# A change to a kernel

A Trainium2 kernel in raw Bass. Each change is traced through the code before it is run; then its result is given, and at the end why.

## The inputs

From the reference program:

~~~python
kernel_name = 'mk_vit_tower_postln_d2_tok_img256_r4_d77a67'
~~~

The reference program's inputs, by name, type and shape:

~~~text
x: float32 [8, 1, 1024, 64]
L0_tok_d_gamma_batched: float32 [1024, 1024]
L0_tok_Wq: float32 [64, 64]
L0_tok_bq: float32 [64]
L0_tok_Wk: float32 [64, 64]
L0_tok_bk: float32 [64]
L0_tok_Wv: float32 [64, 64]
L0_tok_bv: float32 [64]
L0_tok_Wo: float32 [64, 64]
L0_tok_bo: float32 [64]
L0_tok_prelu_a: float32 []
L0_attn_in_proj_w: float32 [256, 64]
L0_attn_conv_w: float32 [128, 1, 4]
L0_attn_conv_b: float32 [128]
L0_attn_sel_w: float32 [48, 128]
L0_attn_dt_w: float32 [128, 16]
L0_attn_dt_b: float32 [128]
L0_attn_A: float32 [128, 16]
L0_attn_D_param: float32 [128]
L0_attn_out_w: float32 [64, 128]
L0_ffn_gate_w: float32 [64, 16]
L0_ffn_gate_b: float32 [16]
L0_ffn_w1: float32 [16, 64, 128]
L0_ffn_w2: float32 [16, 64, 128]
L0_ffn_w3: float32 [16, 128, 64]
L1_attn_w_qkv: float32 [192, 64]
L1_attn_w_proj: float32 [64, 64]
L1_attn_b_proj: float32 [64]
L1_attn_rel_bias: float32 [127]
L1_ffn_route_id: int32 [64]
L1_ffn_Wi: float32 [128, 64]
L1_ffn_bi: float32 [128]
L1_ffn_Wr: float32 [2, 16, 128, 128]
L1_ffn_br: float32 [2, 16, 128]
L1_ffn_Ws: float32 [2, 1, 128, 128]
L1_ffn_bs: float32 [2, 1, 128]
L1_ffn_Wo: float32 [64, 128]
L1_ffn_bo: float32 [64]
~~~

## The kernel

This version passes the check below. Parts that the changes do not touch are left out, as marked.

~~~python
from contextlib import ExitStack
import numpy as np
import concourse.bass as bass
from concourse import mybir
F32 = mybir.dt.float32
BF16 = mybir.dt.bfloat16
I32 = mybir.dt.int32
ALU = mybir.AluOpType
ACT = mybir.ActivationFunctionType
AX = mybir.AxisListType
P = 128
B, T, D = 8, 1024, 64
PAIRS = B // 2
NT = T // P
CH = 512
NC = T // CH
HT = NT // NC
NCH = 256
NN = T // NCH
E = 128
NS = 16
NX = 16
HID = 128
WS, H, HD = 64, 8, 8
NW = T // WS
# ... lines 26 to 31 stand in the diff
OUT_STEPS = [range(OUT_DONE[j], OUT_DONE[j + 1]) for j in range(STEPS)]
MIDDLE_LATE = 3
LOW_LATE = (5, 7)
# ... lines 35 to 38 left out
K_SPLIT = 3
EPS = 1e-5
SUM_STEPS = 6
# ... lines 42 to 50 stand in the diff
    logit_ps=1, x_high=NN, x_rest=NN, x_low=1, x_split=1, x_copied=1, x_third=4, top_diff=1, top_silu=1,
    gates_ready=1, gatesT_ps=1, gates_hi=1, gates_split=1,
    hh_ps=4 * NX, silu_ready=4 * NX, hidden=4 * NX, expert_ps=4 * NX, gate_ps=4 * NX, gate_sb=4 * NX, gated=4 * NX,
# ... lines 54 to 58 left out
    l1_first=NC, l1_second=NC,
    r_ready=2 * NC, squared=4 * NN, var_ps=4 * NN, rstd=4 * NN, h_ready=4 * NN,
)
def build_tower(nc, i, out):
    with ExitStack() as ctx:
        def sb(name, shape, dt=F32):
            return ctx.enter_context(nc.sbuf_tensor(name, shape, dt))
        sem = {n: ctx.enter_context(nc.semaphore(n)) for n in PER}
# ... lines 67 to 71 left out
        decay_loaded = [ctx.enter_context(nc.semaphore(f"decay_loaded{s}")) for s in range(NT)]
# ... lines 73 to 75 left out
        padded = ctx.enter_context(nc.semaphore("padded"))
        conv_folded = ctx.enter_context(nc.semaphore("conv_folded"))
# ... lines 78 to 81 left out
        act_chain = ctx.enter_context(nc.semaphore("act_chain"))
        pair_done = ctx.enter_context(nc.semaphore("pair_done"))
        decayT = sb("decayT", [P, NT, T])
        wq_bd = sb("wq_bd", [P, P])
        wk_bd = sb("wk_bd", [P, P])
        wvo_bd = sb("wvo_bd", [P, P])
        wvT = sb("wvT", [D, D])
# ... lines 89 to 96 stand in the diff
        w_dt = sb("w_dt", [P, E])
        gate_bd = sb("gate_bd", [P, 2 * NX])
        w_a = sb("w_a", [P, 2, NX, HID], BF16)
# ... lines 100 to 113 left out
        route = sb("route", [1, B * NT], I32)
# ... lines 115 to 120 left out
        def v(name, k=0):
            return vec[:, VEC[name] + k:VEC[name] + k + 1]
        vo_row = sb("vo_row", [P, P])
        gate_row = rows[:, 0:NX]
# ... lines 125 to 138 stand in the diff
        dt = steps[:, 0:2 * T].rearrange("p (g t) -> p g t", g=2)
# ... lines 140 to 146 stand in the diff
        table = work[:, 0:LAYERS * NX * WCOL].rearrange("p (l e c) -> p l e c", l=LAYERS, e=NX)
        wsT = scratch[:, 6, 0:LAYERS * HID].rearrange("p (l c) -> p l c", l=LAYERS)
        in_src = scratch[:, 10, 0:E]
        out_sum = scratch[:, 7, 0:(NX + 4) * D // 2].rearrange("p (a b) -> p a b", a=NX + 4)
        w12 = [scratch[:, 4:6], scratch[:, 8:10]]
        x_a = xc[:, 0, :].bitcast(BF16).rearrange("p (g t) -> p g t", g=2)
        x_b = xc[:, 1, :].bitcast(BF16).rearrange("p (g t) -> p g t", g=2)
        x_part = zs[:, 0, :].bitcast(BF16).rearrange("p (k t) -> p k t", k=2)
        x_left = zs[:, 1, :]
        logits, logits2, hit, pick1, pick2, gates = [
            scratch[:, 8 + k // 4, (k % 4) * 256:(k % 4 + 1) * 256].rearrange("p (g e) -> p g e", e=NX)
            for k in range(6)]
        m1 = sb("m1", [P, NT * 2])
        m2 = sb("m2", [P, NT * 2])
        mo = sb("mo", [P, NT * 2])
        g1 = sb("g1", [P, NT * 2])
        g2 = sb("g2", [P, NT * 2])
        gates4 = scratch[:, 10, :].rearrange("p (t r x) -> p t r x", t=NT, r=4)
        gatesT = scratch[:, 11, 0:CH].bitcast(BF16)
        gates_left = scratch[:, 1, :]
        vb = sb("vb", [P, NW, H // 2, 2, 2, HD + 1])
        qb = scratch[:, 8:10].rearrange("p a (w q) -> p (a w) q", q=P)
        rmax = sb("rmax", [P, 2, H])
        rsum = sb("rsum", [P, 2, H])
        ps = ctx.enter_context(nc.psum_tensor("ps", [P, 8, CH], F32))
        def banks(k, n=2):
            return ps[:, k:k + n, :].rearrange("p a b -> p (a b)")
# ... lines 174 to 213 left out
        def norm_chunk(bank, c):
            return banks(bank)[:, c * NCH:(c + 1) * NCH]
# ... lines 216 to 220 left out
        def at(pair, name, n):
            return pair * PER[name] + n
# ... lines 223 to 227 left out
        def _(sp):
# ... lines 229 to 234 left out
                sp.dma_start(dst, src).then_inc(mix_loaded, 16)
            sp.dma_start(xT[:, :], i["x_first"]).then_inc(sem["x_loaded"], 16)
            sp.wait_ge(zeroed, 2)
# ... lines 238 to 244 stand in the diff
                (aq_bd[0:D, 0:D], i["aqT"]), (aq_bd[D:P, D:P], i["aqT"]),
                (ak_bd[0:D, 0:D], i["akT"]), (ak_bd[D:P, D:P], i["akT"]),
                (av_bd[0:D, 0:D], i["avT"]), (av_bd[D:P, D:P], i["avT"]),
# ... lines 248 to 252 left out
            def move(pair, more):
                sp.wait_ge(sem["h_ready"], at(pair, "h_ready", NN))
                sp.wait_ge(sem["stored"], 16)
                if more:
                    sp.dma_start(xT[:, :], i["x_next"][:, bass.ts(pair, T)]).then_inc(sem["x_loaded"], 16)
                for g in range(2):
                    for j in range(NT):
                        expert = sp.value_load(route[:, bass.ds(pair * (2 * NT) + (g * NT + j), 1)],
# ... lines 261 to 265 left out
                sp.dma_start(out[:, bass.ts(pair, T)], h[4][:, :]).then_inc(sem["stored"], 16)
# ... lines 267 to 271 left out
        def _(pool):
            pool.memset(wq_bd[:, :], 0.0)
            pool.memset(wk_bd[:, :], 0.0)
            pool.memset(wvo_bd[:, :], 0.0).then_inc(zeroed, 1)
            pool.memset(gate_bd[:, :], 0.0)
            pool.memset(aq_bd[:, :], 0.0)
# ... lines 278 to 287 stand in the diff
                pool.tensor_tensor(wsT[:, l, :], wsT[:, l, :], ident, ALU.add).then_inc(shared_ready, 1)
            pool.wait_ge(mix_loaded, 16 * MIX_LOADS)
            pool.wait_ge(shared_ready, LAYERS)
            for l in range(LAYERS):
                t = table[:, l, :, 0:HID]
                pool.tensor_tensor(t, t, wsT[:, l, :].unsqueeze(1).to_broadcast([P, NX, HID]), ALU.add)
# ... lines 294 to 302 stand in the diff
            for k in range(1, SUM_STEPS):
                half //= 2
                pool.wait_ge(out_centred, k)
                pool.tensor_tensor(out_sum[:, :, 0:half], out_sum[:, :, 0:half], out_sum[:, :, half:2 * half],
                                   ALU.add).then_inc(out_centred, 1)
            pool.wait_ge(out_centred, SUM_STEPS)
            pool.tensor_scalar(out_sum[:, :, 0], out_sum[:, :, 0], 1.0 / D, 1.0, ALU.mult, ALU.mult)\
                .then_inc(out_centred, 1)
            pool.wait_ge(out_centred, SUM_STEPS + 1)
            pool.tensor_tensor(to_model[:, :, :], to_model[:, :, :],
                               out_sum[:, :, 0:1].to_broadcast([P, NX + 4, D]),
# ... lines 314 to 316 left out
            for m in range(2):
                w = w12[m].rearrange("p a b -> p (a b)").rearrange("p (e c) -> p e c", e=NX)
                left = scratch[:, 10:12].rearrange("p a b -> p (a b)").rearrange("p (e c) -> p e c", e=NX)
                pool.tensor_scalar(w_a[:, m], w, 1.0, 1.0, ALU.mult, ALU.mult).then_inc(w12_split, 1)
# ... lines 321 to 323 left out
                pool.tensor_scalar(w_b[:, m], left, 1.0, 1.0, ALU.mult, ALU.mult).then_inc(w12_split, 1)
                pool.wait_ge(w12_split, 5 * m + 3)
                pool.tensor_tensor(w_c[0][0:D, m], left[0:D], w_b[0:D, m], ALU.subtract)
                pool.tensor_scalar(w_c[1][0:D, m], w_a[0:D, m], 1.0, 1.0, ALU.mult, ALU.mult).then_inc(w12_split, 1)
                pool.wait_ge(w12_split, 5 * m + 4)
                pool.tensor_tensor(w_c[1][D:P, m], left[D:P], w_b[D:P, m], ALU.subtract)
                pool.tensor_scalar(w_c[0][D:P, m], w_a[D:P, m], 1.0, 1.0, ALU.mult, ALU.mult).then_inc(w12_split, 1)
                pool.wait_ge(w12_split, 5 * m + 5)
            with pool.Fori(0, PAIRS) as pair:
                for g in range(2):
                    for n in range(NS):
                        k = g * NS + n
                        if k in U_LATE:
# ... lines 337 to 339 left out
                            pool.tensor_tensor(u[:, 1, cols], dt[:, 1, cols], xc[:, 1, cols],
                                               ALU.mult).then_inc(sem["u_late"], 1)
# ... lines 342 to 345 left out
                        if k < 2 * NS - 1:
                            pool.tensor_tensor(hc_slot(k), hs_slot(k), c_slot(k), ALU.mult).then_inc(sem["hc_ready"], 1)
                for c in range(NC):
                    cols = slice(c * CH, (c + 1) * CH)
                    pool.tensor_tensor(hc_slot(k)[:, cols], hs_slot(k)[:, cols], c_slot(k)[:, cols],
                                       ALU.mult).then_inc(sem["hc_ready"], 1)
                pool.wait_ge(sem["x_low"], at(pair, "x_low", 1))
                for c in range(NC):
                    cols = slice(c * CH, (c + 1) * CH)
                    for g in range(2):
                        own, other = slice(D * g, D * g + D), slice(D * (1 - g), D * (1 - g) + D)
# ... lines 357 to 361 left out
                for j in range(2 * NX - 2):
# ... lines 363 to 366 left out
                    pool.tensor_tensor(acc[:, cols], gated_out(j), acc[:, cols] if j >= 2 else h[1][:, cols],
                                       ALU.add).then_inc(sem["summed"], 2)
# ... lines 369 to 378 left out
        def _(pe):
# ... lines 380 to 382 left out
            pe.matmul(ps[:, 5, 0:D], v("bv")[0:D].to_broadcast([D, P]), wo_tok[:, :], start=True, stop=True)
            pe.matmul(ps[:, 6, 0:2], centre, vec[:, VEC["b_proj"]:VEC["b_proj"] + 2], start=True, stop=True)
            pe.matmul(ps[:, 7, 0:E], sel_dt[:, :], dt_wT[:, :], start=True, stop=True).then_inc(fold_ps, 1)
            with pe.Fori(0, PAIRS) as pair:
                mm = pe.matmul
                def norm(k):
                    for c in range(NN):
                        pe.wait_ge(sem["squared"], at(pair, "squared", NN * k + c + 1))
                        mm(ps[:, VAR_BANKS[k][c], 0:NCH], average, sq[:, c * NCH:(c + 1) * NCH], start=True, stop=True)\
                            .then_inc(sem["var_ps"], 1)
                pe.wait_ge(sem["x_loaded"], at(pair, "x_loaded", 16))
                for c in range(NC):
                    mm(ps[:, c, :], wq_bd[:, :], xT[:, c * CH:(c + 1) * CH], start=True, stop=True)\
                        .then_inc(sem["q_ps"], 1)
                pe.wait_ge(pair_done, pair + 1)
                for c in range(NC):
                    mm(ps[:, 2 + c, :], wk_bd[:, :], xT[:, c * CH:(c + 1) * CH], start=True, stop=True)\
                        .then_inc(sem["k_ps"], 1)
                pe.wait_ge(fold_sb, 1)
                for t in range(NT):
                    m = mm(ps[:, 6 + t // 4, (t % 4) * P:(t % 4 + 1) * P], xT[:, t * P:(t + 1) * P], wvo_bd[:, :],
# ... lines 404 to 451 stand in the diff
                    for c in range(NC):
                        m = mm(ps[:, DT_BANK[g] + c, :], w_dt[:, :], xc[:, g, c * CH:(c + 1) * CH],
                               start=True, stop=True)
                    m.then_inc(sem["dt_ps"], 1)
                def spread_b(k):
                    g, n = divmod(k, NS)
                    pe.wait_ge(sem["sel_split"], at(pair, "sel_split", 1 + NC * g))
# ... lines 459 to 461 left out
                    for c in range(NC):
                        m = mm(ps[:, 2 * (k % 2) + c, :], pick[:, n:n + 1].to_broadcast([P, P]),
                               bc[:, g, c * CH:(c + 1) * CH], start=True, stop=True)
                    m.then_inc(sem["b_ps"], 1)
                def spread_c(k):
                    g, n = divmod(k, NS)
# ... lines 468 to 471 left out
                    for c in range(NC):
                        m = mm(ps[:, 4 + c, :], pick[:, NS + n:NS + n + 1].to_broadcast([P, P]),
                               bc[:, g, c * CH:(c + 1) * CH], start=True, stop=True)
                    m.then_inc(sem["c_ps"], 1)
                def sum_states(k):
                    g, n = divmod(k, NS)
                    pe.wait_ge(sem["hc_ready"], at(pair, "hc_ready", k + 1))
                    if n == 0:
                        pe.wait_ge(sem["sel_read"], at(pair, "sel_read", 2))
# ... lines 481 to 655 left out
                for c in range(NC):
                    pe.wait_ge(sem["l1_first"], at(pair, "l1_first", c + 1))
# ... lines 658 to 664 left out
        def _(act):
# ... lines 666 to 678 left out
            act.activation(w_dt[:, :], ps[:, 7, 0:E], ACT.Copy).then_inc(fold_sb, 1)
            with act.Fori(0, PAIRS) as pair:
# ... lines 681 to 683 left out
                def norm(k):
                    for c in range(NN):
# ... lines 686 to 691 left out
                        act.activation(sq[:, c * NCH:(c + 1) * NCH], res_chunk(k, c), ACT.Square,
                                       bias=res_bias(k) if k >= 2 else 0.0).then_inc(sem["squared"], 1)
                    before = count[0]
                    for c in range(NN + 1):
                        if c < NN:
                            act.wait_ge(sem["var_ps"], at(pair, "var_ps", NN * k + c + 1))
                            act.activation(rs[:, c * NCH:(c + 1) * NCH], ps[:, VAR_BANKS[k][c], 0:NCH], ACT.Ln,
                                           bias=v("eps")).then_inc(act_chain, 1)
                        if c:
                            cols = slice((c - 1) * NCH, c * NCH)
                            act.wait_ge(act_chain, pair * per + before + c)
                            act.activation(rs[:, cols], rs[:, cols], ACT.Exp, scale=-0.5).then_inc(sem["rstd"], 1)
                    count[0] += NN
# ... lines 705 to 726 stand in the diff
                    act.wait_ge(sem["sel_ps"], at(pair, "sel_ps", g + 1))
                    act.activation(bc[:, g, :], banks(SEL_BANK[g]), ACT.Copy).then_inc(sem["sel_hi"], 1)
                def dt_above(g):
                    act.wait_ge(sem["dt_ps"], at(pair, "dt_ps", g + 1))
                    act.activation(dt_pos(g), banks(DT_BANK[g]), ACT.Relu, bias=v("dt_b"))
                def dt_size(g):
                    act.activation(dt_neg(g), banks(DT_BANK[g]), ACT.Abs, bias=v("dt_b")).then_inc(sem["dt_read"], 1)
# ... lines 734 to 736 left out
                def log_dt(g):
                    act.wait_ge(sem["dt_exp"], at(pair, "dt_exp", g + 1))
                    act.activation(dt_neg(g), dt_neg(g), ACT.Ln, bias=v("one")).then_inc(sem["dt_ln"], 1)
# ... lines 740 to 746 left out
                def copy_c(k):
# ... lines 748 to 750 left out
                    act.activation(c_slot(k), banks(4), ACT.Copy).then_inc(sem["c_sb"], 1)
# ... lines 752 to 763 left out
                for k in range(2, 2 * NS):
# ... lines 765 to 769 left out
                    if k == NS + 2:
                        act.wait_ge(sem["y_summed"], at(pair, "y_summed", NS))
                        act.activation(y_sum, banks(6), ACT.Copy).then_inc(sem["y_copied"], 1)
# ... lines 773 to 776 left out
                for g in range(2):
                    own = slice(D * g, D * g + D)
# ... lines 779 to 781 left out
                for g in range(2):
                    own, other = slice(D * g, D * g + D), slice(D * (1 - g), D * (1 - g) + D)
                    m = act.activation(x_a[other, g, cols], x_left[own, cols], ACT.Copy)
                m.then_inc(sem["x_copied"], 1)
                for j in range(STEPS):
                    if j == LEAD - 1:
                        act.wait_ge(sem["gatesT_ps"], at(pair, "gatesT_ps", 1))
                        act.activation(gatesT, banks(6), ACT.Copy).then_inc(sem["gates_hi"], 1)
                    for k in (2 * j, 2 * j + 1) if j < 2 * NX else ():
# ... lines 791 to 795 left out
                        if k == 0:
                            act.wait_ge(sem["top_diff"], at(pair, "top_diff", 1))
                            act.activation(g2[:, :], g1[:, :], ACT.Silu).then_inc(sem["top_silu"], 1)
# ... lines 799 to 805 left out
                def q_blocks(c):
                    act.wait_ge(sem["aq_ps"], at(pair, "aq_ps", c + 1))
                    for g in range(2):
                        half = slice(D * g, D * g + D)
# ... lines 810 to 843 left out
                for c in range(NC):
                    act.wait_ge(sem["f_in_ps"], at(pair, "f_in_ps", 2 * c + 1))
                    act.activation(ffn_in(0, 0)[:, c * CH:(c + 1) * CH], ps[:, c, :], ACT.Relu, bias=v("bi"))\
                       .then_inc(sem["f0_first"], 1)
                for l in range(LAYERS):
                    name = "l0_ps" if l == 0 else "l1_ps"
                    for c in range(NC):
                        act.wait_ge(sem[name], at(pair, name, 2 * c + 1))
                        for t in range(c * HT, (c + 1) * HT):
                            m = act.activation(ffn_in(l + 1, 0)[:, t * P:(t + 1) * P],
                                               ps[:, (4 if l == 0 else 0) + c, (t % HT) * P:(t % HT + 1) * P],
                                               ACT.Relu, bias=w_ring[:, l, 0, t, HID:HID + 1])
                        m.then_inc(sem["l0_first" if l == 0 else "l1_first"], 1)
                norm(3)
# ... lines 858 to 870 stand in the diff
                count, per = [0], DVE_CHAIN
                def then(ins):
                    link(dve, dve_chain, per, pair, count, ins)
                def norm(k):
                    for c in range(NN):
                        cols = slice(c * NCH, (c + 1) * NCH)
                        r = res_chunk(k, c)
                        dve.wait_ge(sem["rstd"], at(pair, "rstd", NN * k + c + 1))
                        if k >= 2:
                            dve.scalar_tensor_tensor(out=h[k + 1][:, cols], in0=r, scalar=res_bias(k), in1=rs[:, cols],
                                                     op0=ALU.add, op1=ALU.mult).then_inc(sem["h_ready"], 1)
                        else:
                            dve.tensor_tensor(h[k + 1][:, cols], r, rs[:, cols], ALU.mult)\
# ... lines 884 to 893 left out
                def rest(c):
                    cols = slice(c * NCH, (c + 1) * NCH)
                    dve.wait_ge(sem["x_high"], at(pair, "x_high", c + 1))
                    dve.tensor_tensor(x_left[:, cols], h[1][:, cols], x_part[:, 0, cols],
# ... lines 898 to 946 stand in the diff
                    dve.wait_ge(sem["sel_hi"], at(pair, "sel_hi", g + 1))
                    dve.tensor_tensor(rest_of(g)[D:P], banks(SEL_BANK[g])[D:P], bc[D:P, g, :], ALU.subtract)\
                       .then_inc(sem["sel_read"], 1)
                def split_middle(g):
                    dve.wait_ge(sem["sel_read"], at(pair, "sel_read", g + 1))
                    then(dve.tensor_copy(bc[D:P, g, :], rest_of(g)[D:P]))
                def split_low(g, cols):
                    dve.tensor_tensor(bc[96:P, g, cols], rest_of(g)[96:P, cols], bc[96:P, g, cols], ALU.subtract)\
                       .then_inc(sem["sel_split"], 1)
# ... lines 956 to 959 left out
                split_low(0, slice(0, T))
                dve.wait_ge(sem["dt_ln"], at(pair, "dt_ln", 1))
                dve.tensor_tensor(dt[:, 0, :], dt_pos(0), dt_neg(0), ALU.add).then_inc(sem["dt_ready"], 1)
                dve.wait_ge(sem["dt_ready"], at(pair, "dt_ready", 1))
                dve.tensor_tensor(u[:, 0, :], dt[:, 0, :], xc[:, 0, :], ALU.mult).then_inc(sem["u_ready"], 1)
# ... lines 965 to 973 left out
                def scan(k):
# ... lines 975 to 978 left out
                    dve.tensor_tensor_scan(hs_slot(k), dA_slot(k), dbu_slot(k), 0.0,
                                           ALU.mult, ALU.add).then_inc(sem["scanned"], 1)
# ... lines 981 to 984 left out
                for k in range(1, 2 * NS):
# ... lines 986 to 993 left out
                    if k in DT_LATE:
# ... lines 995 to 997 left out
                        dve.tensor_tensor(dt[:, 1, cols], dt_pos(1)[:, cols], dt_neg(1)[:, cols],
                                          ALU.add).then_inc(sem["dt_late"], 1)
# ... lines 1000 to 1003 left out
                        dve.scalar_tensor_tensor(out=u[:, 0, cols], in0=xc[:, 0, cols], scalar=v("D"),
                                                 in1=y_sum[:, cols], op0=ALU.mult, op1=ALU.add)\
# ... lines 1006 to 1012 left out
                for c in range(NC):
                    cols = slice(c * CH, (c + 1) * CH)
                    dve.wait_ge(sem["y_summed"], at(pair, "y_summed", 2 * NS + c))
                    dve.scalar_tensor_tensor(out=u[:, 1, cols], in0=xc[:, 1, cols], scalar=v("D"),
                                             in1=ps[:, 6 + c, :], op0=ALU.mult, op1=ALU.add).then_inc(sem["y_read"], 1)
# ... lines 1018 to 1023 left out
                for g in range(2):
                    own, other = slice(D * g, D * g + D), slice(D * (1 - g), D * (1 - g) + D)
# ... lines 1026 to 1029 left out
                def multiply(k):
# ... lines 1031 to 1033 left out
                    dve.tensor_tensor(hidden_slot(k), scratch[:, 0, (k % 2) * CH:(k % 2 + 1) * CH], ps[:, 2 + k % 2, :],
                                      ALU.mult).then_inc(sem["hidden"], 1)
# ... lines 1036 to 1069 left out
                dve.tensor_copy(gates4, gates[:, :, :].rearrange("p (t g) e -> p t (g e)", g=2).unsqueeze(2)
                                .to_broadcast([P, NT, 4, 2 * NX])).then_inc(sem["gates_ready"], 1)
# ... lines 1072 to 1080 left out
                def gate(j):
# ... lines 1082 to 1085 left out
                    dve.tensor_tensor(gated_out(j), gate_slot(j), ps[:, 4 + j % 2, :],
                                      ALU.mult).then_inc(sem["gated"], 2)
                    if j >= 2 * NX - 2:
                        dve.wait_ge(sem["gated"], at(pair, "gated", 2 * (j + 1)))
                        dve.wait_ge(sem["summed"], at(pair, "summed", 2 * j))
                        half = acc[:, (j % 2) * CH:(j % 2 + 1) * CH]
                        dve.tensor_tensor(half, gated_out(j), half, ALU.add).then_inc(sem["summed"], 2)
# ... lines 1093 to 1102 left out
                def k_blocks(c):
                    dve.wait_ge(sem["k_copied"], at(pair, "k_copied", c + 1))
                    for hh in range(K_SPLIT, H):
                        dve.tensor_scalar(kb[:, NW // NC * c:NW // NC * (c + 1), hh, :],
                                          k_sb[:, c * CH:(c + 1) * CH].rearrange("p (a b) -> p a b", b=WS),
                                          head_mask[:, hh:hh + 1], None, ALU.mult).then_inc(sem["k_blocks_dve"], 1)
                k_blocks(0)
                def att_norm(m_):
# ... lines 1111 to 1114 left out
                    for g in range(2):
                        half = slice(D * g, D * g + D)
# ... lines 1117 to 1119 left out
                    for g in range(2):
                        half = slice(D * g, D * g + D)
# ... lines 1122 to 1125 left out
                for s in range(NW + 4):
# ... lines 1127 to 1138 left out
                    if s == 1:
                        dve.wait_ge(sem["av_ps"], at(pair, "av_ps", 2))
                        av = banks(4).rearrange("p (w g hp d) -> p w g hp d", w=NW, g=2, hp=H // 2)
                        for a in range(2):
                            half = slice(D * a, D * a + D)
                            for g in range(2):
                                dve.tensor_copy(vb[half, :, :, g, a, 0:HD], av[half, :, g, :, :]).then_inc(sem["v_blocks"], 1)
# ... lines 1146 to 1148 left out
                for c in range(NC):
                    dve.wait_ge(sem["f_in_ps"], at(pair, "f_in_ps", 2 * c + 2))
                    dve.tensor_scalar(ffn_in(0, 1)[:, c * CH:(c + 1) * CH], ps[:, 2 + c, :], v("bi"), 0.0,
                                      ALU.add, ALU.max).then_inc(sem["f0_second"], 1)
                for l in range(LAYERS):
                    name = "l0_ps" if l == 0 else "l1_ps"
                    for c in range(NC):
                        dve.wait_ge(sem[name], at(pair, name, 2 * c + 2))
                        for t in range(c * HT, (c + 1) * HT):
                            m = dve.tensor_scalar(ffn_in(l + 1, 1)[:, t * P:(t + 1) * P],
# ... lines 1159 to 1166 stand in the diff
MIX_LOADS = 11
LOADS = 23
ACT_CHAIN = 16
DVE_CHAIN = 31
def kernel(**a):
    import ml_dtypes
    import numpy as _np
# ... lines 1174 to 1176 left out
    a = {k: _np.asarray(x) for k, x in a.items()}
    f32 = _np.float32
    def col(x):
        x = x.reshape(-1)
        return _np.concatenate([x] * (P // x.size)).reshape(P, 1)
    vecs = dict(
        bq=col(a["L0_tok_bq"]), bk=col(a["L0_tok_bk"]), bv=col(a["L0_tok_bv"]),
        prelu=_np.broadcast_to(a["L0_tok_prelu_a"], (P, 1)), bo_tok=col(a["L0_tok_bo"]),
        conv_b=col(a["L0_attn_conv_b"]), dt_b=col(a["L0_attn_dt_b"]), A=a["L0_attn_A"], D=col(a["L0_attn_D_param"]),
        b_proj=col(a["L1_attn_b_proj"]), bo=col(a["L1_ffn_bo"]), bi=col(a["L1_ffn_bi"]),
        bs=a["L1_ffn_bs"].reshape(LAYERS, HID).T, eps=_np.full((P, 1), EPS, f32), one=_np.ones((P, 1), f32),
# ... lines 1188 to 1192 left out
    windows = _np.lib.stride_tricks.sliding_window_view(a["L1_attn_rel_bias"], WS)[::-1]
    rows = _np.concatenate([
        _np.broadcast_to(a["L0_ffn_gate_b"], (P, NX)),
        _np.concatenate([windows, windows])], axis=1)
    part = _np.arange(P)
    same = (part[:, None] // D == part[None, :] // D).astype(f32)
    head = (part[:, None] % D // HD == _np.arange(H)[None, :]).astype(f32)
    consts = _np.concatenate([
        _np.eye(P, dtype=f32), _np.eye(P, dtype=f32) - same / D, same / D, head,
        _np.broadcast_to(NX - _np.arange(NX, dtype=f32), (P, NX))], axis=1)
    pick = _np.zeros((P, 2 * NS), ml_dtypes.bfloat16)
    for q in (0, 2, 3):
# ... lines 1205 to 1215 stand in the diff
    br = a["L1_ffn_br"].transpose(2, 0, 1)[..., None]
    xT = a["x"].reshape(2, PAIRS, T, D).transpose(0, 3, 1, 2).reshape(P, PAIRS * T)
    arrays = dict(
        x_first=xT[:, 0:T], x_next=xT[:, T:],
        decayT=a["L0_tok_d_gamma_batched"].T.reshape(NT, P, T).transpose(1, 0, 2),
        wq=a["L0_tok_Wq"], wk=a["L0_tok_Wk"], wvT=a["L0_tok_Wv"].T, wo_tok=a["L0_tok_Wo"],
        vec=_np.concatenate(columns, axis=1), rows=rows, consts=consts, pick=pick,
        taps=taps, in_xT=in_projT[:, 0:E],
        in_zT=in_projT[:, E:], selT=_np.concatenate([sel[NS:]] * 4).T, sel_dt=sel[:NS],
        dt_wT=a["L0_attn_dt_w"].T, out_wT=a["L0_attn_out_w"].T, gate_w=a["L0_ffn_gate_w"],
        w1=a["L0_ffn_w1"].transpose(1, 0, 2).reshape(D, 2, T), w2=a["L0_ffn_w2"].transpose(1, 0, 2).reshape(D, 2, T),
        w3=a["L0_ffn_w3"].transpose(1, 0, 2),
        aqT=qkv[0:D].T, akT=qkv[D:2 * D].T, avT=qkv[2 * D:3 * D].T, projT=a["L1_attn_w_proj"].T,
        fiT=a["L1_ffn_Wi"].T, foT=a["L1_ffn_Wo"].T, wsT=a["L1_ffn_Ws"].reshape(LAYERS, HID, HID).transpose(2, 0, 1),
        table=_np.concatenate([wr, br], axis=3), route=a["L1_ffn_route_id"].reshape(2, PAIRS, NT)
        .transpose(1, 0, 2).reshape(1, B * NT),
# ... lines 1232 to 1234 left out
    for name, x in arrays.items():
        x = _np.ascontiguousarray(x)
# ... lines 1237 to 1244 left out
~~~

## The check

Each version is built for the chip and then run in the instruction-level simulator with its race detector on. The run must end, and the outputs must be finite and agree with the reference within bounds. A version can fail by a data race, a semaphore race, a deadlock, NaN or inf, wrong values, a read of memory that it has not written, or a refusal by the build. The simulator fills memory that was never written with NaN and refuses most reads of bytes that still belong to an earlier tile.

## Change 1, to the kernel above

~~~diff
--- before.py
+++ after.py
@@ -26,6 +26,10 @@
 LAYERS = 2
 LEAD = 5
 HIDDEN_RING = 2 * LEAD + 2
+UNITS = NC * NT
+UNIT_BANK = (0, 2, 6)
+PAD = 4
+LAGS = 4
 CATCH_UP = (2 * NX - 6, 2 * NX - 4, 2 * NX - 2)
 STEPS = 2 * NX + LEAD - len(CATCH_UP)
 OUT_DONE = [max(0, j - LEAD) + sum(x < j for x in CATCH_UP) for j in range(STEPS + 1)]
@@ -42,9 +46,9 @@
 WCOL = HID + 1
 PER = dict(
     x_loaded=16, w_routed=16 * LAYERS * 2 * NT, stored=16,
-    q_ps=NC, k_ps=NC, vw_ps=2, qk_sb=2 * NC, k_late=NC, k_zero=2, vw_sb=2, scores=2 * NT, masked=2 * NT, retained=2 * NT * NC,
-    y_pos=2 * NC, y_neg=2 * NC, h0_ready=2 * NC, taps_ready=4,
-    xin_ps=2, z_ps=2, z_ready=2, xc_ready=2, sel_ps=2, dt_ps=2, sel_hi=2, sel_read=2, sel_split=1 + NC,
+    q_ps=NC, k_ps=NC, vw_ps=2, q_sb=NC, k_tok_sb=NC, vw_sb=2, scores=UNITS, masked=UNITS, retained=UNITS,
+    y_pos=NC, y_neg=NC, h0_ready=NC,
+    xin_ps=NC, z_ps=NC, z_ready=2 * NC, xc_ready=2 * NC, sel_ps=2, dt_ps=2, sel_hi=2, sel_read=2, sel_split=1 + NC,
     dt_read=2, dt_exp=2, dt_ln=2, dt_ready=1, dt_late=NN, u_ready=1, u_late=NN,
     b_ps=2 * NS, c_ps=2 * NS, dA_ready=2 * NS, c_sb=2 * NS, dbu_ready=2 * NS, scanned=2 * NS, hc_ready=2 * NS + 1,
     y_summed=2 * NS + 1, y_copied=1, y_read=2 * NC, gated_y=2 * NC,
@@ -89,8 +93,8 @@
         wo_tok = sb("wo_tok", [D, D])
         vec = sb("vec", [P, i["vec"].shape[1]])
         rows = sb("rows", [P, i["rows"].shape[1]])
-        in_z = sb("in_z", [P, 2, E])
-        in_x = sb("in_x", [P, 2, 2, E])
+        in_z = sb("in_z", [P, E])
+        in_x = sb("in_x", [P, LAGS, E])
         selT = sb("selT", [P, P])
         sel_dt = sb("sel_dt", [NS, E])
         dt_wT = sb("dt_wT", [NS, E])
@@ -125,14 +129,14 @@
         rel_row = rows[:, NX:NX + WS]
         bc = sb("bc", [P, 2, T], BF16)
         xT = bc[:, :, :].bitcast(F32).rearrange("p a b -> p (a b)")
-        even, odd = sb("h_even", [P, T]), sb("h_odd", [P, T])
+        padded_even, odd = sb("h_even", [P, PAD + T]), sb("h_odd", [P, T])
+        even = padded_even[:, PAD:PAD + T]
         h = [even, odd, even, odd, even]
         work = sb("work", [P, 4 * T + 32])
         y_sum = work[:, 0:T]
         k_sb = work[:, 0:T]
         sq, rs = [work[:, k * T:(k + 1) * T] for k in (1, 2)]
         acc = work[:, 3 * T:4 * T]
-        taps = sb("taps", [P, 2, T + 3])
         xc = sb("xc", [P, 2, T])
         zs = sb("zs", [P, 2, T])
         steps = sb("steps", [P, LAYERS * 2 * NT * WCOL])
@@ -140,7 +144,7 @@
         u = steps[:, 2 * T:4 * T].rearrange("p (g t) -> p g t", g=2)
         scratch = sb("scratch", [P, 12, T])
         q_tok = steps[:, 0:T]
-        k_tok = [steps[:, (1 + g) * T:(2 + g) * T] for g in range(2)]
+        k_tok = steps[:, T:2 * T]
         vw = xc[:, 0, :].rearrange("p (a b) -> p a b", a=NT)
         y_pos, y_neg = zs[:, 0, :], zs[:, 1, :]
         w_ring = steps[:, :].rearrange("p (l g t c) -> p l g t c", l=LAYERS, g=2, t=NT)
@@ -238,7 +242,7 @@
             for s in range(NT):
                 sp.dma_start(decayT[:, s, :], i["decayT"][:, s, :]).then_inc(decay_loaded[s], 16)
             for dst, src in [
-                (in_src[0:D, :], i["in_xT"]), (in_src[D:P, :], i["in_xT"]), (in_x[:, :, :, :], i["taps"]), (in_z[0:D, 0, :], i["in_zT"]), (in_z[D:P, 1, :], i["in_zT"]), (selT[:, :], i["selT"]),
+                (in_src[0:D, :], i["in_xT"]), (in_src[D:P, :], i["in_xT"]), (in_x[:, :, :], i["taps"]), (in_z[0:D, :], i["in_zT"]), (in_z[D:P, :], i["in_zT"]), (selT[:, :], i["selT"]),
                 (pick[:, :], i["pick"]), (out_wT, i["out_wT"]), (w3, i["w3"]),
                 (foT, i["foT"]), (fiT[0:D, 0, :], i["fiT"]), (fiT[D:P, 1, :], i["fiT"]),
                 (gate_bd[0:D, 0:NX], i["gate_w"]), (gate_bd[D:P, NX:2 * NX], i["gate_w"]),
@@ -278,10 +282,9 @@
             pool.memset(ak_bd[:, :], 0.0)
             pool.memset(av_bd[:, :], 0.0)
             pool.memset(projT, 0.0)
-            pool.memset(in_z[:, :, :], 0.0)
             pool.memset(fiT[:, :, :], 0.0).then_inc(zeroed, 1)
             pool.memset(vb[:, :, :, :, :, :], 0.0)
-            pool.memset(taps[:, :, :], 0.0).then_inc(padded, 1)
+            pool.memset(padded_even[:, 0:PAD], 0.0).then_inc(padded, 1)
             pool.wait_ge(table_loaded, 16 * 2)
             pool.wait_ge(mix_loaded, 16 * MIX_LOADS)
             for l in range(LAYERS):
@@ -294,9 +297,8 @@
                 t = table[:, l, :, HID]
                 pool.tensor_scalar(t, t, v("bs", l), None, ALU.add).then_inc(table_ready, 1)
             pool.wait_ge(loaded, 16 * LOADS)
-            pool.tensor_tensor(in_x[:, :, :, :].rearrange("p a b e -> p (a b) e"),
-                               in_x[:, :, :, :].rearrange("p a b e -> p (a b) e"),
-                               in_src[:, :].unsqueeze(1).to_broadcast([P, 4, E]), ALU.mult).then_inc(conv_folded, 1)
+            pool.tensor_tensor(in_x[:, :, :], in_x[:, :, :],
+                               in_src[:, :].unsqueeze(1).to_broadcast([P, LAGS, E]), ALU.mult).then_inc(conv_folded, 1)
             half = D // 2
             pool.tensor_tensor(out_sum, to_model[:, :, 0:half], to_model[:, :, half:D],
                                ALU.add).then_inc(out_centred, 1)
@@ -404,48 +406,53 @@
                            start=True, stop=True)
                     if t % 4 == 3:
                         m.then_inc(sem["vw_ps"], 1)
-                def scores(k):
-                    g, s = divmod(k, NT)
-                    pe.wait_ge(sem["qk_sb"], at(pair, "qk_sb", 2 * NC))
-                    pe.wait_ge(sem["k_late"], at(pair, "k_late", NC))
-                    pe.wait_ge(sem["k_zero"], at(pair, "k_zero", 2))
-                    if k >= 2:
-                        pe.wait_ge(sem["masked"], at(pair, "masked", k - 1))
-                    for c in range(NC):
-                        m = mm(ps[:, 2 * (k % 2) + c, :], k_tok[g][:, s * P:(s + 1) * P],
-                               q_tok[:, c * CH:(c + 1) * CH], start=True, stop=True)
+                def scores(n):
+                    c, s = divmod(n, NT)
+                    pe.wait_ge(sem["q_sb"], at(pair, "q_sb", NC))
+                    pe.wait_ge(sem["k_tok_sb"], at(pair, "k_tok_sb", NC if n else 1))
+                    if n == 2:
+                        pe.wait_ge(sem["vw_sb"], at(pair, "vw_sb", 2))
+                    if n >= 3:
+                        pe.wait_ge(sem["masked"], at(pair, "masked", n - 2))
+                    for g in range(2):
+                        half = slice(D * g, D * g + D)
+                        m = mm(ps[:, UNIT_BANK[n % 3] + g, :], k_tok[half, s * P:(s + 1) * P],
+                               q_tok[half, c * CH:(c + 1) * CH], start=True, stop=True)
                     m.then_inc(sem["scores"], 1)
                 scores(0)
-                for k in range(2 * NT):
-                    g, s = divmod(k, NT)
-                    half = slice(D * g, D * g + D)
-                    if k + 1 < 2 * NT:
-                        scores(k + 1)
-                    pe.wait_ge(sem["masked"], at(pair, "masked", k + 1))
+                scores(1)
+                for n in range(UNITS):
+                    c, s = divmod(n, NT)
+                    if n + 2 < UNITS:
+                        scores(n + 2)
+                    pe.wait_ge(sem["masked"], at(pair, "masked", n + 1))
                     pe.wait_ge(sem["vw_sb"], at(pair, "vw_sb", 2))
-                    for c in range(NC):
-                        m = mm(ps[half, 4 + c, :], vw[:, s, half], scratch[:, k % 4, c * CH:(c + 1) * CH],
+                    for g in range(2):
+                        half = slice(D * g, D * g + D)
+                        m = mm(ps[half, 4 + c, :], vw[:, s, half], scratch[:, n % 4, g * CH:(g + 1) * CH],
                                start=(s == 0), stop=(s == NT - 1))
-                        m.then_inc(sem["retained"], 1)
+                    m.then_inc(sem["retained"], 1)
                 pe.wait_ge(loaded, 16 * LOADS)
                 pe.wait_ge(conv_folded, 1)
-                for g in range(2):
-                    pe.wait_ge(sem["taps_ready"], at(pair, "taps_ready", 2 * g + 2))
-                    for c in range(NC):
-                        for lag in range(2):
-                            m = mm(ps[:, 2 * g + c, :], in_x[:, g, lag, :],
-                                   taps[:, g, c * CH + 3 - 2 * lag:c * CH + 3 - 2 * lag + CH],
-                                   start=(lag == 0), stop=(lag == 1))
+                pe.wait_ge(padded, 1)
+                for c in range(NC):
+                    pe.wait_ge(sem["h0_ready"], at(pair, "h0_ready", c + 1))
+                    for lag in range(LAGS):
+                        for g in range(2):
+                            half = slice(D * g, D * g + D)
+                            m = mm(ps[:, 2 * g + c, :], in_x[half, lag, :],
+                                   padded_even[half, PAD + c * CH - lag:PAD + c * CH - lag + CH],
+                                   start=(lag == 0), stop=(lag == LAGS - 1))
                     m.then_inc(sem["xin_ps"], 1)
-                    pe.wait_ge(sem["h0_ready"], at(pair, "h0_ready", 2 * NC))
-                    for c in range(NC):
-                        m = mm(ps[:, 4 + 2 * g + c, :], in_z[:, g, :], h[0][:, c * CH:(c + 1) * CH],
+                    for g in range(2):
+                        half = slice(D * g, D * g + D)
+                        m = mm(ps[:, 4 + 2 * g + c, :], in_z[half, :], h[0][half, c * CH:(c + 1) * CH],
                                start=True, stop=True)
                     m.then_inc(sem["z_ps"], 1)
                 for g in range(2):
-                    pe.wait_ge(sem["xc_ready"], at(pair, "xc_ready", 2))
+                    pe.wait_ge(sem["xc_ready"], at(pair, "xc_ready", 2 * NC))
                     if g:
-                        pe.wait_ge(sem["z_ready"], at(pair, "z_ready", 2))
+                        pe.wait_ge(sem["z_ready"], at(pair, "z_ready", 2 * NC))
                     for c in range(NC):
                         m = mm(ps[:, SEL_BANK[g] + c, :], selT[:, :], xc[:, g, c * CH:(c + 1) * CH], start=True, stop=True)
                     m.then_inc(sem["sel_ps"], 1)
@@ -705,22 +712,20 @@
                 for c in range(NC):
                     act.wait_ge(sem["q_ps"], at(pair, "q_ps", c + 1))
                     act.activation(q_tok[:, c * CH:(c + 1) * CH], ps[:, c, :], ACT.Identity, bias=v("bq"))\
-                       .then_inc(sem["qk_sb"], 1)
-                for c in range(NC):
-                    act.wait_ge(sem["k_ps"], at(pair, "k_ps", c + 1))
-                    act.activation(k_tok[0][0:D, c * CH:(c + 1) * CH], ps[0:D, 2 + c, :], ACT.Identity, bias=v("bk")[0:D])\
-                       .then_inc(sem["qk_sb"], 1)
-                for g in range(2):
-                    half = slice(D * g, D * g + D)
-                    for c in range(NC):
-                        act.wait_ge(sem["retained"], at(pair, "retained", NC * ((g + 1) * NT - 1) + c + 1))
-                        act.activation(y_pos[half, c * CH:(c + 1) * CH], ps[half, 4 + c, :], ACT.Relu,
-                                       bias=v("bo_tok")[half]).then_inc(sem["y_pos"], 1)
-                for g in range(2):
-                    act.wait_ge(sem["xin_ps"], at(pair, "xin_ps", g + 1))
-                    act.activation(xc[:, g, :], banks(2 * g), ACT.Silu, bias=v("conv_b")).then_inc(sem["xc_ready"], 1)
-                    act.wait_ge(sem["z_ps"], at(pair, "z_ps", g + 1))
-                    act.activation(zs[:, g, :], banks(4 + 2 * g), ACT.Silu).then_inc(sem["z_ready"], 1)
+                       .then_inc(sem["q_sb"], 1)
+                for c in range(NC):
+                    act.wait_ge(sem["retained"], at(pair, "retained", NT * (c + 1)))
+                    act.activation(y_pos[:, c * CH:(c + 1) * CH], ps[:, 4 + c, :], ACT.Relu,
+                                   bias=v("bo_tok")).then_inc(sem["y_pos"], 1)
+                for c in range(NC):
+                    cols = slice(c * CH, (c + 1) * CH)
+                    act.wait_ge(sem["xin_ps"], at(pair, "xin_ps", c + 1))
+                    for g in range(2):
+                        act.activation(xc[:, g, cols], ps[:, 2 * g + c, :], ACT.Silu, bias=v("conv_b"))\
+                           .then_inc(sem["xc_ready"], 1)
+                    act.wait_ge(sem["z_ps"], at(pair, "z_ps", c + 1))
+                    for g in range(2):
+                        act.activation(zs[:, g, cols], ps[:, 4 + 2 * g + c, :], ACT.Silu).then_inc(sem["z_ready"], 1)
                 act.preload_act_table_set("natural_log_exp_and_others")
                 act.wait_ge(w12_split, 10)
                 def first_parts(g):
@@ -858,13 +863,9 @@
                 assert count[0] == per, count[0]
         @block.vector
         def _(dve):
-            def clear_k():
-                for g in range(2):
-                    dve.memset(k_tok[g][D * (1 - g):D * (1 - g) + D, :], 0.0).then_inc(sem["k_zero"], 1)
             dve.wait_ge(padded, 1)
             for a in range(2):
                 dve.memset(vb[D * a:D * a + D, :, :, :, a, HD:HD + 1], 1.0)
-            clear_k()
             dve.memset(m1[:, :], 0.0).then_inc(pair_done, 1)
             dve.wait_ge(mix_loaded, 16 * MIX_LOADS)
             with dve.Fori(0, PAIRS) as pair:
@@ -898,49 +899,37 @@
                                       ALU.subtract).then_inc(sem["x_rest"], 1)
                 for c in range(NC):
                     dve.wait_ge(sem["k_ps"], at(pair, "k_ps", c + 1))
-                    dve.tensor_scalar(k_tok[1][D:P, c * CH:(c + 1) * CH], ps[D:P, 2 + c, :], v("bk")[D:P], None,
-                                      ALU.add).then_inc(sem["k_late"], 1)
+                    dve.tensor_scalar(k_tok[:, c * CH:(c + 1) * CH], ps[:, 2 + c, :], v("bk"), None,
+                                      ALU.add).then_inc(sem["k_tok_sb"], 1)
                 for c in range(2):
                     dve.wait_ge(sem["vw_ps"], at(pair, "vw_ps", c + 1))
                     dve.tensor_tensor(vw[:, 4 * c:4 * c + 4, :], ps[:, 6 + c, :].rearrange("p (a b) -> p a b", a=4),
                                       vo_row[:, :].unsqueeze(1).to_broadcast([P, 4, P]), ALU.add)\
                        .then_inc(sem["vw_sb"], 1)
-                def shrink(g, c):
-                    half = slice(D * g, D * g + D)
+                def shrink(c):
                     cols = slice(c * CH, (c + 1) * CH)
-                    dve.wait_ge(sem["y_pos"], at(pair, "y_pos", NC * g + c + 1))
-                    dve.tensor_scalar(y_neg[half, cols], ps[half, 4 + c, :], v("bo_tok")[half], 0.0,
+                    dve.wait_ge(sem["y_pos"], at(pair, "y_pos", c + 1))
+                    dve.tensor_scalar(y_neg[:, cols], ps[:, 4 + c, :], v("bo_tok"), 0.0,
                                       ALU.add, ALU.min).then_inc(sem["y_neg"], 1)
-                    dve.wait_ge(sem["y_neg"], at(pair, "y_neg", NC * g + c + 1))
-                    if g == 0 and c == 0:
+                    dve.wait_ge(sem["y_neg"], at(pair, "y_neg", c + 1))
+                    if c == 0:
                         dve.wait_ge(sem["stored"], at(pair, "stored", 16))
-                    dve.scalar_tensor_tensor(out=h[0][half, cols], in0=y_neg[half, cols], scalar=v("prelu")[half],
-                                             in1=y_pos[half, cols], op0=ALU.mult, op1=ALU.add)\
+                    dve.scalar_tensor_tensor(out=h[0][:, cols], in0=y_neg[:, cols], scalar=v("prelu"),
+                                             in1=y_pos[:, cols], op0=ALU.mult, op1=ALU.add)\
                        .then_inc(sem["h0_ready"], 1)
-                def taps_now(g):
-                    own = slice(D * g, D * g + D)
-                    dve.wait_ge(sem["h0_ready"], at(pair, "h0_ready", NC * (g + 1)))
-                    dve.tensor_copy(taps[own, g, 3:3 + T], h[0][own, :]).then_inc(sem["taps_ready"], 1)
-                def taps_before(g):
-                    own, other = slice(D * g, D * g + D), slice(D * (1 - g), D * (1 - g) + D)
-                    dve.tensor_copy(taps[other, g, 4:3 + T], h[0][own, 0:T - 1]).then_inc(sem["taps_ready"], 1)
-                for k in range(2 * NT):
-                    dve.wait_ge(decay_loaded[k % NT], 16)
-                    dve.wait_ge(sem["scores"], at(pair, "scores", k + 1))
-                    if k in (NT + 2, NT + 4):
-                        shrink(0, (k - NT - 2) // 2)
-                    if k == NT + 6:
-                        taps_now(0)
-                    if k == NT + 7:
-                        taps_before(0)
-                    if k >= 4:
-                        dve.wait_ge(sem["retained"], at(pair, "retained", NC * (k - 3)))
-                    dve.tensor_tensor(scratch[:, k % 4], banks(2 * (k % 2)), decayT[:, k % NT, :], ALU.mult)\
-                       .then_inc(sem["masked"], 1)
-                for c in range(NC):
-                    shrink(1, c)
-                taps_now(1)
-                taps_before(1)
+                for n in range(UNITS):
+                    c, s = divmod(n, NT)
+                    dve.wait_ge(decay_loaded[s], 16)
+                    dve.wait_ge(sem["scores"], at(pair, "scores", n + 1))
+                    if n == NT + 4:
+                        shrink(0)
+                    if n >= 4:
+                        dve.wait_ge(sem["retained"], at(pair, "retained", n - 3))
+                    b = UNIT_BANK[n % 3]
+                    dve.tensor_tensor(scratch[:, n % 4].rearrange("p (g t) -> p g t", g=2), ps[:, b:b + 2, :],
+                                      decayT[:, s, c * CH:(c + 1) * CH].unsqueeze(1).to_broadcast([P, 2, CH]),
+                                      ALU.mult).then_inc(sem["masked"], 1)
+                shrink(1)
                 def rest_of(g):
                     return scratch[:, 6] if g == 0 else y_sum
                 def sel_rest(g):
@@ -1159,8 +1148,6 @@
                                                   ps[:, (6 if l == 0 else 2) + c, (t % HT) * P:(t % HT + 1) * P],
                                                   w_ring[:, l, 1, t, HID:HID + 1], 0.0, ALU.add, ALU.max)
                         m.then_inc(sem["l0_second" if l == 0 else "l1_second"], 1)
-                dve.wait_ge(sem["l1_first"], at(pair, "l1_first", NC))
-                clear_k()
                 norm(3)
                 dve.memset(m1[:, :], 0.0).then_inc(pair_done, 1)
                 assert count[0] == per, count[0]
@@ -1205,11 +1192,7 @@
         pick[32 * q + _np.arange(2 * NS), _np.arange(2 * NS)] = 1
     in_projT = a["L0_attn_in_proj_w"].T
     conv_w = a["L0_attn_conv_w"].reshape(E, 4)
-    taps = _np.empty((P, 2, 2, E), f32)
-    for g in range(2):
-        for lag in range(2):
-            taps[D * g:D * g + D, g, lag] = conv_w[:, 3 - 2 * lag]
-            taps[D * (1 - g):D * (1 - g) + D, g, lag] = conv_w[:, 2 - 2 * lag]
+    taps = _np.broadcast_to(conv_w.T[::-1], (P, LAGS, E))
     sel = a["L0_attn_sel_w"]
     qkv = a["L1_attn_w_qkv"]
     wr = a["L1_ffn_Wr"].transpose(3, 0, 1, 2)
~~~

### Trace

1. Hunks in order.
 - Constants: UNITS=16, UNIT_BANK=(0,2,6), PAD=4, LAGS=4.
 - PER: new `q_sb`, `k_tok_sb`; `scores`, `masked`, `retained` become 16; `y_pos`, `y_neg`, `h0_ready` become 2; `xc_ready`, `z_ready` become 4; `qk_sb`, `k_late`, `k_zero`, `taps_ready` go.
 - `in_z` [P,E], `in_x` [P,4,E]; `h_even` gets 4 pad columns; `taps` buffer goes; `k_tok` is one slice of `steps`.
 - SP loads: new destinations for `taps` and `in_zT`.
 - Pool: `in_z` memset goes, `padded` moves to the pad memset, fold in the new shape.
 - PE: scores, conv and z in 64-row halves, retained in halves of the output partitions.
 - ACT: q copy, full-height `y_pos`, `xc`/`zs` by chunk.
 - DVE: full-height `k_tok`, `shrink(c)`, mask by unit; `clear_k` and an `l1_first` wait go.
 - Host: `taps` array.

2. Loads and shapes. The changed list line still holds six pairs, so `LOADS = 23` stands. `in_x` is [128,4,128], and the host array is `broadcast_to(conv_w.T[::-1], (P, LAGS, E))`, the same shape. `in_z[0:D, :]` and `in_z[D:P, :]` each take a 64x128 array, so all of `in_z` is loaded and its memset is not needed. Space shrinks by the whole `taps` buffer; closed.

3. Are the convolution weights right? Index lag holds `conv_w[:, 3 - lag]`, and PE reads `padded_even[half, PAD + c * CH - lag: ...]`, which is h0[t-lag]. The old code paired w[3] with t, w[2] with t-1 through the shifted half, w[1] with t-2 and w[0] with t-3. These agree. The fold multiplies by `in_src`, which holds in_xT on both halves, so each half is a complete 64-row projection. For c=0, lag=3 the read starts at column 1; columns 0 to 3 are zeroed by Pool, and PE has `pe.wait_ge(padded, 1)`. `even` starts at column 4, so writes through h[0], h[2] and h[4] leave the pad alone.

4. Scores, first trips. Unit 0 writes banks 0 and 1; `q_sb` at 2 shows that ACT has read both. `k_tok_sb` at 1 covers columns 0 to 511, and s=0 needs 0 to 127. Unit 1 writes banks 2 and 3, which held k; the wait is for 2, so DVE has read both. Unit 2 writes banks 6 and 7, which held vw; `vw_sb` at 2 closes that. Unit 3 reuses 0 and 1 and waits `masked` 1. Unit 15 waits `masked` 13, that is unit 12, the previous user of banks 0 and 1.

5. Does a row-tile collision arise? The Trainium skill's PSUM page says that two row tiles may not write one bank and quadrant at once. In scores, g=0 goes to bank b and g=1 to b+1. In conv, g=0 goes to bank c and g=1 to 2+c; z goes to 4+c and 6+c. Concurrent halves thus differ in bank. Bank 2 changes from low-row scores (unit 13) to high-row conv, with `masked` 16 between. Retained uses the full K and halves of the output partitions, so `start` clears only its own quadrants.

6. Mask and retained. DVE unit n writes `scratch[:, n % 4]` as [g,t]; PE reads columns g*512 onward. Unit 4 waits `retained` 1, which PE gives after both g matmuls of unit 0. Unit 15 waits 12, for unit 11. The decay slice is keyed by block s and query columns of c, matching a score tile whose partitions are keys; the broadcast over g gives [P,2,512] on all three operands.
 Can it lock? PE trip n issues scores n+2, needing `masked` n, then needs `masked` n+1. DVE unit n+1 needs `retained` n-2, already issued. No cycle. At n=12 `shrink(0)` needs `retained` 8, which depends on masks 0 to 7 only.

7. Shrink. ACT waits `retained` 8, then 16, and reads bank 4, then 5. While bank 4 is read, PE accumulates in bank 5. DVE reads the bank only after `y_pos` c+1, so ACT and DVE do not share it. The `stored` wait stays before the first write of h[0].

8. `zs` is also `y_pos` and `y_neg`. Does z for c=0, issued after `h0_ready` 1, damage `shrink(1)`? ACT writes `zs[:, g, 0:512]`; `shrink(1)` uses columns 512 to 1023 of both planes. `shrink(0)` finished its reads before `h0_ready` 1. Bank 4 is free by then, and `shrink(1)` reads bank 5, which z writes only after `h0_ready` 2. Likewise `xc[:, 0]` holds `vw`: ACT's first write waits `xin_ps` 1, from a matmul behind every retained one, and the TensorE page states that matmuls complete in program order.

9. Conv and sel. Conv c=0 fills banks 0 and 2, and c=1 fills 1 and 3; ACT reading 0 and 2 meets PE writing 1 and 3, which are different banks. `xin_ps` sits on the last lag of g=1, after all lags of g=0. Sel waits `xc_ready` 4 and, for g=1, `z_ready` 4: 2*NC increments each per pair. SEL_BANK is not printed, but those waits cover all the ACT reads of the same banks as before.

10. Removal of `clear_k`. With K=64 halves the zeros in `k_tok` are no longer read. The lost `l1_first` wait guarded the clear. Does the next pair's `k_tok` write meet an ACT read of `w_ring`? `k_tok` starts at column 1024; the ACT bias of l=0, t=7 is column 7*129+128=1031, an overlap. ACT reads it in the layer loop ahead of `norm(3)`, and DVE `norm(3)` waits `rstd` produced after that; ScalarE is strict FIFO. PE's own l0 reads of the ring precede its next k matmul. DVE's bias reads are covered by its own wait on `rstd` in `norm(3)`, since `rstd` comes through PE and ACT after those reads. Closed.
 `norm(3)` writes h[4] only after `rstd`, which comes through PE and ACT after the last layer, so the dropped wait left nothing there unguarded.

11. Legality. `k_tok[half]` and `q_tok[half]` start at 0 or 64 in both operands; outputs are 512 fp32, one bank. DVE ops take one PSUM tensor each. The Pool fold touches SBUF only. Any left-out wait on the resized semaphores cannot be checked; printed users match their new totals.

12. Weighing: no fault was found. The riskiest access is the early chunked `zs` write over `y_pos`/`y_neg`, closed by the column split and `pe.wait_ge(sem["h0_ready"], at(pair, "h0_ready", c + 1))`. The forecast is a pass, with small doubt from omitted lines.

Verdict before the run: it passes the check (chance of passing: 88 in 100).

### Result

The version passed the check. It also gave the right result on a Trainium2 chip.

## Why change 1 passed

A near version failed with a data race:

~~~text
PsumBankConflict: PSUM bank conflict (core 0): PE WRITE(ps) and the earlier Activation READ(ps) both use PSUM bank 1, partitions 0-31, and nothing orders them: the earlier instruction is Activation instruction #14 and engine PE is only synchronized with Activation instructions through #13.
Prior Instruction I-3541 : ACT Activation wait:S[q_ps]>=R[Activation_tmp_3538] out=[dt.float32@steps_set+512:[[4128, 128], [1, 512]]] in=[dt.float32@ps_set+512:[[4096, 128], [1, 512]], dt.float32@vec_set:[[31, 128], [1, 1]], 1, 0] func=ActivationFunctionType.Identity  update:S[q_sb]++1
[cut]
~~~

From that version to this one:

~~~diff
--- before.py
+++ after.py
@@ -409,5 +409,5 @@
                 def scores(n):
                     c, s = divmod(n, NT)
-                    pe.wait_ge(sem["q_sb"], at(pair, "q_sb", c + 1))
+                    pe.wait_ge(sem["q_sb"], at(pair, "q_sb", NC))
                     pe.wait_ge(sem["k_tok_sb"], at(pair, "k_tok_sb", NC if n else 1))
                     if n == 2:
~~~

The tightest place is the first score unit. `scores(0)` writes `ps[:, UNIT_BANK[n % 3] + g, :]` for g = 0 and 1, so banks 0 and 1 together, while its columns belong only to c = 0. Bank 1 still holds the second q chunk, which ACT copies with `act.activation(q_tok[:, c * CH:(c + 1) * CH], ps[:, c, :], ACT.Identity, bias=v("bq"))`.

The line that protects it is `pe.wait_ge(sem["q_sb"], at(pair, "q_sb", NC))`: NC = 2, and ACT raises `q_sb` once per chunk, so both banks have been read before PE writes.

The near version waited for `c + 1`, which is 1 for unit 0. That covers the `q_tok` columns that the matmul reads but not the bank that it overwrites. Its message fits exactly: PE WRITE(ps) against Activation READ(ps) on bank 1, the earlier one reading `ps_set+512`, writing `steps_set+512` and updating `q_sb`; PE was synchronized only through instruction #13, and the reader is #14.

The rule is in the message (one bank, same partitions, nothing orders them) and on the Trainium skill's PSUM page, where two engines on one bank and quadrant at once raise `PSUM_COLLISION`.

The trace in hindsight. The forecast was right. Step 4 decided it: "`q_sb` at 2 shows that ACT has read both" is the very guard that the near version lacked. The last step ranked the early `zs` write over `y_pos` and `y_neg` as riskiest; the near run instead shows the bank 1 reuse as the place that broke. Step 9 left SEL_BANK unprinted and rested on its waits, and step 11 left omitted waits on the resized semaphores open; the simulator pass settles both for the checker. The chip run gave the right result; it does not prove every ordering.

To carry over. When a matmul's output is re-tiled across PSUM banks, size its wait by the last reader of every bank that it writes, not only by the operand columns that it reads.
